# Moving one time chunk of the state read-out from the Vector engine to ScalarE and GpSimd, with new semaphores and a reused convolution scratch

A Trainium2 kernel in raw Bass, reviewed for correctness before it was run.

## The reference

~~~python
import numpy as np
import jax
import jax.numpy as jnp
def _softmax(x, axis=-1):
    return jax.nn.softmax(x, axis=axis)
def _gelu(x):
    return jax.nn.gelu(x, approximate=True)
def _silu(x):
    return jax.nn.silu(x)
def _sigmoid(x):
    return jax.nn.sigmoid(x)
def _layernorm(x, axis=-1, eps=1e-05):
    m = jnp.mean(x, axis=axis, keepdims=True)
    v = jnp.var(x, axis=axis, keepdims=True)
    return (x - m) / jnp.sqrt(v + eps)
def _scatter_add(tgt, idx, src, axis=0):
    return tgt.at[idx].add(src)
def _segment_sum(src, seg, n):
    return jax.ops.segment_sum(src, seg, n)
kernel_name = 'mk_recurrent_d1_jaxref_r8_84aeb4'
def setup_inputs(seed: int=0):
    np.random.seed(seed)
    _w = jnp.asarray
    def _L0_attn_setup():
        import jax, jax.numpy as jnp
        import numpy as np
        H = 512
        D = 1024
        N = 16
        K = 4
        R = 32
        BATCH = 1
        L = 256
        EPS = 1e-06
        def _rmsnorm(x, w):
            return x * jax.lax.rsqrt(jnp.mean(x * x, axis=-1, keepdims=True) + EPS) * w
        key = jax.random.key(seed)
        ks = jax.random.split(key, 10)
        s = 0.02
        return {'hidden_states': jax.random.normal(ks[0], (BATCH, L, H), jnp.float32), 'W_in': jax.random.normal(ks[1], (2 * D, H), jnp.float32) * s, 'conv_w': jax.random.normal(ks[2], (D, K), jnp.float32) * s, 'conv_b': jax.random.normal(ks[3], (D,), jnp.float32) * s, 'Wx': jax.random.normal(ks[4], (R + 2 * N, D), jnp.float32) * s, 'dt_ln_w': jnp.ones((R,), jnp.float32), 'b_ln_w': jnp.ones((N,), jnp.float32), 'c_ln_w': jnp.ones((N,), jnp.float32), 'Wdt': jax.random.normal(ks[5], (D, R), jnp.float32) * s, 'dt_bias': jax.random.normal(ks[6], (D,), jnp.float32) * s, 'A': -jnp.exp(jax.random.normal(ks[7], (D, N), jnp.float32) * 0.5), 'D_param': jnp.ones((D,), jnp.float32), 'W_out': jax.random.normal(ks[8], (H, D), jnp.float32) * s}
    _L0_attn_in = _L0_attn_setup()
    def _L0_ffn_setup():
        import jax, jax.numpy as jnp
        import numpy as np
        HIDDEN = 512
        INTER = 1376
        key = jax.random.key(seed)
        k0, k1, k2, k3 = jax.random.split(key, 4)
        scale_h = 1.0 / np.sqrt(HIDDEN)
        scale_i = 1.0 / np.sqrt(INTER)
        return {'x': jax.random.normal(k0, (4, 32, HIDDEN), dtype=jnp.float32), 'w_gate': jax.random.normal(k1, (INTER, HIDDEN), dtype=jnp.float32) * scale_h, 'w_up': jax.random.normal(k2, (INTER, HIDDEN), dtype=jnp.float32) * scale_h, 'w_down': jax.random.normal(k3, (HIDDEN, INTER), dtype=jnp.float32) * scale_i}
    _L0_ffn_in = _L0_ffn_setup()
    _d = {'L0_attn_hidden_states': _L0_attn_in['hidden_states'], 'L0_attn_W_in': _L0_attn_in['W_in'], 'L0_attn_conv_w': _L0_attn_in['conv_w'], 'L0_attn_conv_b': _L0_attn_in['conv_b'], 'L0_attn_Wx': _L0_attn_in['Wx'], 'L0_attn_dt_ln_w': _L0_attn_in['dt_ln_w'], 'L0_attn_b_ln_w': _L0_attn_in['b_ln_w'], 'L0_attn_c_ln_w': _L0_attn_in['c_ln_w'], 'L0_attn_Wdt': _L0_attn_in['Wdt'], 'L0_attn_dt_bias': _L0_attn_in['dt_bias'], 'L0_attn_A': _L0_attn_in['A'], 'L0_attn_D_param': _L0_attn_in['D_param'], 'L0_attn_W_out': _L0_attn_in['W_out'], 'L0_ffn_w_gate': _L0_ffn_in['w_gate'], 'L0_ffn_w_up': _L0_ffn_in['w_up'], 'L0_ffn_w_down': _L0_ffn_in['w_down']}
    _x0 = _d['L0_attn_hidden_states']
    _d['L0_attn_hidden_states'] = jax.random.normal(jax.random.fold_in(jax.random.key(seed), 1), (4, 512, 512), dtype=_x0.dtype)
    del _x0
    return _d
def reference(L0_attn_hidden_states, L0_attn_W_in, L0_attn_conv_w, L0_attn_conv_b, L0_attn_Wx, L0_attn_dt_ln_w, L0_attn_b_ln_w, L0_attn_c_ln_w, L0_attn_Wdt, L0_attn_dt_bias, L0_attn_A, L0_attn_D_param, L0_attn_W_out, L0_ffn_w_gate, L0_ffn_w_up, L0_ffn_w_down):
    def _L0_attn_ref(hidden_states, W_in, conv_w, conv_b, Wx, dt_ln_w, b_ln_w, c_ln_w, Wdt, dt_bias, A, D_param, W_out):
        import jax, jax.numpy as jnp
        import numpy as np
        H = 512
        D = 1024
        N = 16
        K = 4
        R = 32
        BATCH = 1
        L = 256
        EPS = 1e-06
        def _rmsnorm(x, w):
            return x * jax.lax.rsqrt(jnp.mean(x * x, axis=-1, keepdims=True) + EPS) * w
        proj = hidden_states @ W_in.T
        u, gate = jnp.split(proj, 2, axis=-1)
        x = jnp.transpose(u, (0, 2, 1))
        x = jax.lax.conv_general_dilated(x, conv_w[:, None, :], window_strides=(1,), padding=[(K - 1, 0)], dimension_numbers=('NCH', 'OIH', 'NCH'), feature_group_count=D)
        u = jax.nn.silu(jnp.transpose(x, (0, 2, 1)) + conv_b)
        ssm_p = u @ Wx.T
        dt, Bm, Cm = jnp.split(ssm_p, [R, R + N], axis=-1)
        dt = _rmsnorm(dt, dt_ln_w)
        Bm = _rmsnorm(Bm, b_ln_w)
        Cm = _rmsnorm(Cm, c_ln_w)
        delta = jax.nn.softplus(dt @ Wdt.T + dt_bias)
        def step(state, xs):
            d_t, B_t, C_t, u_t = xs
            dA = jnp.exp(d_t[..., None] * A)
            state = dA * state + (d_t * u_t)[..., None] * B_t[:, None, :]
            y_t = jnp.einsum('bdn,bn->bd', state, C_t)
            return (state, y_t)
        init = jnp.zeros((hidden_states.shape[0], D, N), hidden_states.dtype)
        xs = (jnp.swapaxes(delta, 0, 1), jnp.swapaxes(Bm, 0, 1), jnp.swapaxes(Cm, 0, 1), jnp.swapaxes(u, 0, 1))
        _, ys = jax.lax.scan(step, init, xs)
        y = jnp.swapaxes(ys, 0, 1) + u * D_param
        y = y * jax.nn.silu(gate)
        return y @ W_out.T
    def _L0_ffn_ref(x, w_gate, w_up, w_down):
        import jax, jax.numpy as jnp
        import numpy as np
        HIDDEN = 512
        INTER = 1376
        gate = jax.nn.silu(jnp.einsum('bsh,ih->bsi', x, w_gate))
        up = jnp.einsum('bsh,ih->bsi', x, w_up)
        return jnp.einsum('bsi,hi->bsh', gate * up, w_down)
    x = L0_attn_hidden_states
    xn = _layernorm(x, axis=-1)
    s = _L0_attn_ref(xn, L0_attn_W_in, L0_attn_conv_w, L0_attn_conv_b, L0_attn_Wx, L0_attn_dt_ln_w, L0_attn_b_ln_w, L0_attn_c_ln_w, L0_attn_Wdt, L0_attn_dt_bias, L0_attn_A, L0_attn_D_param, L0_attn_W_out)
    g = _silu(_L0_ffn_ref(xn, L0_ffn_w_gate, L0_ffn_w_up, L0_ffn_w_down))
    x = x + s * g
    return x
_drawn_inputs = setup_inputs
def setup_inputs(seed=0):
    import zlib
    import numpy as np
    out = dict(_drawn_inputs(seed))
    spreads = {'L0_attn_dt_ln_w': (1.0, 0.2),
     'L0_attn_b_ln_w': (1.0, 0.2),
     'L0_attn_c_ln_w': (1.0, 0.2),
     'L0_attn_D_param': (1.0, 0.2)}
    factors = {}
    for name, (base, spread) in spreads.items():
        noise = np.random.default_rng([zlib.crc32(name.encode()), seed]).standard_normal(out[name].shape)
        drawn = base * np.exp(spread * noise) if base else spread * noise
        out[name] = jnp.asarray(drawn.astype(out[name].dtype))
    for name, factor in factors.items():
        out[name] = (out[name] * factor).astype(out[name].dtype)
    return out
~~~

## The kernel before

This version passed the check below.

Parts that the change does not touch are left out, as marked.

~~~python
import numpy as np
import concourse.bass as bass
from concourse import mybir
from concourse.alu_op_type import AluOpType as ALU
from contextlib import ExitStack
NB, T, H, D, N, R, KC, I = 4, 512, 512, 1024, 16, 32, 4, 1376
P = 128
KH, KD, KI, TC = H // P, D // P, -(-I // P), T // P
HF = 2
JH = KD // HF
UNITS = N * HF
SLOTS = 2 * UNITS
SCANS = UNITS * JH
PAIRS = KD // 2
F = R + 2 * N
G = R + 1
FN = F + 1
LN_EPS, RMS_EPS = 1e-5, 1e-6
Z_MAX = 88.0
W_RING, HI_RING, B_RING, U_RING, H_BANKS = 2, 2, 2, 3, 2
FFN0, GATE1, OUT0, U0, DOWN0, GATE0 = 0, 11, 13, 17, 21, 27
ENTRIES = 29
TAIL_DOWN, TAIL_OUT = 29, 35
FIRST = [U0, U0 + 1, U0 + 2, U0 + 3, GATE0, GATE0 + 1]
LAST = list(range(OUT0 + 4)) + 2 * [TAIL_DOWN + d for d in range(6)] + [TAIL_OUT + o for o in range(4)]
N_SPLIT = 19
S_FFN, S_GATE1, S_XT, S_OUT, S_U, S_DOWN, S_GATE0 = 0, 22, 26, 27, 35, 43, 55
S_YB1, S_Z1, S_OT, S_YB0, S_SSM, S_DTT, S_Z0 = 1, 5, 36, 40, 48, 54, 57
S_TAIL_DOWN, S_TAIL_OUT = (36, 44), 53
def split_order():
    jobs = [(FFN0 + t, S_FFN + 2 * t) for t in range(KI)]
    jobs += [(GATE1 + e, S_GATE1 + 2 * e) for e in range(2)]
    jobs += [(U0 + e, S_U + 2 * e) for e in range(4)]
    jobs += [(GATE0 + e, S_GATE0 + 2 * e) for e in range(2)]
    return [(o, k, s) for o, (k, s) in enumerate(jobs)]
SPLITS = split_order()
HI_AT = {s + 1: (o, k) for o, k, s in SPLITS}
LO_AT = {s + 2: (o, k) for o, k, s in SPLITS}
ORDINAL = {k: o for o, k, s in SPLITS}
def dbu_buffer(s):
    return s % U_RING if s < SLOTS - 1 else 1
def dbu_free(s):
    before = max(r for r in range(s - SLOTS, s) if dbu_buffer(r % SLOTS) == dbu_buffer(s))
    return 2 * (before + 1)
def load_order(first, last):
    acts = [(2 * i + 0.5, "row", i) for i in range(UNITS - B_RING)]
    if not last:
        acts += [(SLOTS - 2.5, "b_rows", 0), (SLOTS - 1.5, "row", UNITS - 1)]
    used = [(s + 1.5, k) for o, k, s in SPLITS if first]
    if not first:
        used += [(S_OUT + 2 * e + 3.7, OUT0 + e) for e in range(4)]
    if last:
        used += [(S_TAIL_DOWN[m] + d + 2.7, U0 + 6 * m + d) for m in range(2) for d in range(6)]
        used += [(S_TAIL_OUT + 3.7, U0 + 12), (S_TAIL_OUT + 5.7, U0 + 13)]
# ... lines 55 to 70 left out
def build(nc, x, w_ring, w_x, w_dt, conv_w, conv_b, a_par, d_par, ln_w, ident_d, out):
    fp32 = mybir.dt.float32
    fp32r = mybir.dt.float32r
    ACT = mybir.ActivationFunctionType
    AX = mybir.AxisListType
    ctx = ExitStack()
    with ctx:
        def sb(name, shape, dtype=fp32):
            return ctx.enter_context(nc.sbuf_tensor("sb_" + name, shape, dtype))
        def ps(name):
            return ctx.enter_context(nc.psum_tensor(name, [P, T], fp32))
        def sem(name):
            return ctx.enter_context(nc.semaphore(name))
# ... lines 84 to 101 left out
        sgate = sb("sgate", [P, KD, T])
        ssm = sb("ssm", [P, TC, F])
        nrm = sb("nrm", [P, TC, FN])
        cs = sb("cs", [P, TC, N])
        dtB = sb("dtB", [G + N, T])
        bb = sb("bb", [P, B_RING, T])
        dBu = sb("dBu", [P, U_RING, 2, T])
        h = sb("h", [P, 2, JH, T])
        yT = sb("yT", [P, TC, D])
        cth = sb("cth", [P, 2, T])
        gT = sb("gT", [P, KH, T])
        xio = sb("xio", [P, TC, H])
        S = sb("S", [P, KI, T])
        stats = sb("stats", [P, TC, 6])
        mv = sb("mv", [P, 3, TC])
        rstd = sb("rstd", [P, 2, TC])
        ms = sb("ms", [P, 3, TC, 3])
        pj = [ps(f"pj{i}") for i in range(4)]
        dA = [ps(f"dA{i}") for i in range(2)]
        hT = [ps(f"hT{i}") for i in range(H_BANKS)]
        first_ssm_bank = hT + dA
        first_u_bank = [hT[0]] + pj + pj[:3]
        first_z_bank = hT + pj[2:]
        tail_bank = dA + hT
        w_cache = nc.dram_tensor("w_cache", [N_SPLIT, P, 2, 2, H], fp32, kind="Internal").ap()
        b_dram = nc.dram_tensor("b_rows", [N, T], fp32, kind="Internal").ap()
        const_in = sem("const_in")
        id_in = sem("id_in")
        x0_in = [sem(f"x0_in{t}") for t in range(TC)]
        init_done = sem("init_done")
# ... lines 132 to 167 left out
        sp_done = sem("sp_done")
        del_done = sem("del_done")
        v_done = sem("v_done")
        ud_done = sem("ud_done")
        dA_done = sem("dA_done")
        dBu_done = sem("dBu_done")
        scan_done = sem("scan_done")
        hT_ps = sem("hT_ps")
        y_done = sem("y_done")
        gt_ps = sem("gt_ps")
        gtt_done = sem("gtt_done")
        sg_done = sem("sg_done")
        fg_ps = sem("fg_ps")
        fu_ps = sem("fu_ps")
        fth_done = sem("fth_done")
        fs_done = sem("fs_done")
        f_done = sem("f_done")
        dn_ps = sem("dn_ps")
        gth_done = sem("gth_done")
        g_done = sem("g_done")
        yb_ps = sem("yb_ps")
        yu_done = sem("yu_done")
        yg_done = sem("yg_done")
# ... lines 191 to 199 left out
        N_CONST = 16 * (len(consts) + 1)
# ... lines 201 to 223 left out
        def _(sp):
# ... lines 225 to 239 left out
            for m in range(B_RING):
                row(m)
            def sequence(b, first, last):
                def used(k):
                    if last and k >= U0:
# ... lines 245 to 261 left out
                def from_cache(o):
                    c = b + 1 if o < 2 else b
                    if o < 2:
                        if first:
                            sp.wait_ge(wc_out[o], 16 * len(range(o, N_SPLIT, 2)))
                        sp.wait_ge(gt_ps, c * KD + 4 - 2 * o)
                    elif o < GATE1 + 2:
# ... lines 269 to 274 left out
                for what, k, after in load_order(first, last):
                    if after == "x_last":
                        sp.wait_ge(out_dma, b * 16)
                    if what == "row":
                        sp.wait_ge(dBu_done, b * SLOTS + 2 * k + 2)
                        row(k + B_RING)
                    elif what == "used":
# ... lines 282 to 284 left out
                    elif what == "b_rows":
                        sp.wait_ge(dBu_done, b * SLOTS + SLOTS - 1)
                        write_b(b + 1)
                        row(0)
# ... lines 289 to 297 left out
            for c in range(TC):
                sp.wait_ge(o_done, (NB - 1) * TC + c + 1)
                sp.dma_start(out[NB - 1, c * P:(c + 1) * P, :], xio[:, c, :]).then_inc(out_dma, 16)
            sp.wait_ge(out_dma, (NB - 1 + TC) * 16)
        @block.scalar
        def _(act):
            act.dma_start(ident[:, :], ident_d).then_inc(id_in, 16)
            for dst, src in consts:
                act.dma_start(dst[:], src).then_inc(const_in, 16)
            act.dma_start(lnw[:, :], ln_w.partition_broadcast(P)).then_inc(const_in, 16)
            nc.scalar.preload_act_table_set("exp_and_others")
            xT_bank = [pj[2], pj[3], pj[2], pj[3]]
            first_xT_bank = pj
            def round_x(c, k, bank):
                act.wait_ge(xT_ps, c * KH + k + 1)
                nc.scalar.copy(x_hi[:, k, :], bank[:, :]).then_inc(xh_done, 1)
            def round_w(slot, buf):
                nc.scalar.copy(w_hi[:, buf], ring[:, slot]).then_inc(hi_done, 1)
            def round_first(p):
                act.wait_ge(w_in[p % W_RING], 16 * (p // W_RING + 1))
# ... lines 318 to 333 left out
            def first_tap(c, j, bank):
# ... lines 335 to 338 left out
                nc.scalar.activation(un[:, j, :], bank[:, :], ACT.Identity, bias=cb[:, j:j + 1],
                                     scale=cw[:, j, KC - 1:KC]).then_inc(tap0_done, 1)
            def conv_tanh(c, j):
                act.wait_ge(tap_done, (c * KD + j + 1) * (KC - 1))
                if j >= 2:
                    act.wait_ge(u_done, c * KD + j - 1)
                nc.scalar.activation(cth[:, j % 2, :], un[:, j, :], ACT.Tanh).then_inc(th_done, 1)
            def conv_plus1(c, j):
                act.wait_ge(th_done, c * KD + j + 1)
                nc.scalar.activation(cth[:, j % 2, :], cth[:, j % 2, :], ACT.Copy, bias=1.0).then_inc(th1_done, 1)
            def copy_squares(t, p_ssm):
                nc.scalar.copy(ssm[:, t, :], p_ssm)
                nc.scalar.activation(nrm[:, t, 0:R], p_ssm[:, :, 0:R], ACT.Square)
                nc.scalar.activation(nrm[:, t, G:FN], p_ssm[:, :, R:F], ACT.Square).then_inc(sq_done, 1)
            def squares(c):
                act.wait_ge(ssm_ps, c + 1)
                act.wait_ge(cs_done, c)
                copy_squares(slice(0, TC), pj[3][:, 0:TC * F].rearrange("p (c f) -> p c f", f=F))
            def hand_dt(c, bank):
                act.wait_ge(dtT_ps, c + 1)
                if not (isinstance(c, int) and c == 0):
                    act.wait_ge(z_ps, c * KD)
                    act.wait_ge(b_out, c * 16)
                nc.scalar.copy(dtB[:, :], bank[0:G + N, :]).then_inc(dtT_done, 1)
            def softplus_exp(c, j, bank):
                act.wait_ge(z_ps, c * KD + j + 1)
                r = j % JH
                nc.scalar.activation(delta[:, j, :], bank[:, :], ACT.Relu)
                nc.scalar.activation(xio[:, r, :], bank[:, :], ACT.Abs).then_inc(za_done, 1)
                act.wait_ge(za_done, evacuated(c, j))
                nc.scalar.activation(xio[:, r, :], xio[:, r, :], ACT.Exp, scale=-1.0).then_inc(ze_done, 1)
            def softplus_log(c, j):
                act.wait_ge(ze_done, c * KD + j + 1)
                nc.scalar.activation(xio[:, j % JH, :], xio[:, j % JH, :], ACT.Ln, bias=1.0).then_inc(sp_done, 1)
            def gate_tanh(c, j, bank):
                act.wait_ge(gt_ps, c * KD + j + 1)
                nc.scalar.activation(sgate[:, j, :], bank[:, :], ACT.Tanh, scale=0.5).then_inc(gtt_done, 1)
            for p in range(HI_RING):
                round_first(p)
# ... lines 378 to 394 left out
            nc.scalar.preload_act_table_set("natural_log_exp_and_others")
            hand_dt(0, dA[0])
            for p in range(2):
                for j in (2 * p, 2 * p + 1):
                    act.wait_ge(z_ps, j + 1)
                    nc.scalar.activation(xio[:, j, :], first_z_bank[j][:, :], ACT.Exp).then_inc(ze_done, 1)
                for j in (2 * p, 2 * p + 1):
                    softplus_log(0, j)
            gate_tanh(0, 1, pj[1])
            def sequence(b, first, last):
                def decay(s):
                    hf = s // UNITS
                    for e in range(2):
                        g = 2 * s + e
                        n, j = g // JH % N, hf * JH + g % JH
                        if n == 0 and e == 0:
                            act.wait_ge(del_done, b * PAIRS + j // 2 + 1)
                        if not (first and g < 2):
                            act.wait_ge(scan_done, b * SCANS + g - 1)
                        nc.scalar.activation(dA[g % 2][:, :], delta[:, j, :], ACT.Exp,
                                             scale=apar[:, j, n:n + 1]).then_inc(dA_done, 1)
                def side(s):
                    if first and s < 2:
                        gate_tanh(0, s + 2, pj[s])
                    t = (s - S_FFN - 4) // 2
                    if s % 2 == 0 and 0 <= t < KI:
                        act.wait_ge(fg_ps, b * KI + t + 1)
                        if not first:
                            act.wait_ge(dn_ps, b * 3 * KH)
                        nc.scalar.activation(S[:, t, :], pj[2 * t % 3][:, :], ACT.Tanh, scale=0.5).then_inc(fth_done, 1)
                    j = s - S_Z1 - 3 + JH
                    if JH <= j < KD:
# ... lines 427 to 441 left out
                    if 0 <= p < PAIRS:
                        if p == 0 and not first:
                            act.wait_ge(op_ps, b * KH)
                        for j in (2 * p, 2 * p + 1):
                            nc.scalar.activation(u[:, j, :], un[:, j, :], ACT.Copy,
                                                 scale=dpar[:, j:j + 1]).then_inc(ud_done, 1)
                    if last:
                        if s in (S_TAIL_DOWN[0] + 9, S_TAIL_DOWN[1] + 9):
# ... lines 450 to 452 left out
                            for c in (2 * m, 2 * m + 1):
                                nc.scalar.activation(gT[:, c, :], pj[c][:, :], ACT.Tanh, scale=0.5).then_inc(gth_done, 1)
                        return
                    j = s - S_U - 4
# ... lines 457 to 463 left out
                    if (s - S_DOWN) % 3 == 0 and 0 <= e < KH:
                        act.wait_ge(dn_ps, b * 3 * KH + 3 * e + 3)
                        if e == 0 and not first:
                            act.wait_ge(oT_ps, b * TC)
                        nc.scalar.activation(gT[:, e, :], pj[(e + 1) % 2][:, :], ACT.Tanh, scale=0.5).then_inc(gth_done, 1)
                    if s == S_SSM + 5:
                        squares(b + 1)
# ... lines 471 to 476 left out
                        gate_tanh(b + 1, j, pj[(2, 1, 0, 2)[j]])
                    j = s - S_Z0 - 3
                    if 0 <= j < JH:
                        if j == 0 and not first:
                            act.wait_ge(out_dma, b * 16)
                        softplus_exp(b + 1, j, pj[3])
                    if s in (S_Z0 + 5, S_Z0 + 6):
                        for j in (0, 1) if s == S_Z0 + 5 else (2, 3):
                            softplus_log(b + 1, j)
                for s in range(SLOTS):
                    decay(s)
                    side(s)
                    if s in HI_AT and first:
                        round_entry(b, *HI_AT[s])
            sequences(act, sequence)
        @block.gpsimd
        def _(pool):
            pool.wait_ge(init_done, 2)
            def power_ln(c):
                pool.wait_ge(ln_var, c + 1)
                nc.gpsimd.tensor_tensor(rstd[:, 1, :], rstd[:, 0, :], half[:, 0:TC], ALU.pow).then_inc(ln_rstd, 1)
            def power_rms(c):
                pool.wait_ge(mse_done, (c + 1) * 2)
                nc.gpsimd.tensor_tensor(ms[:, 2].rearrange("p c g -> p (c g)"), ms[:, 1].rearrange("p c g -> p (c g)"),
                                        half[:, :], ALU.pow).then_inc(rms_done, 1)
            def rest_w(slot, buf, count):
                pool.wait_ge(hi_done, count)
                nc.gpsimd.tensor_tensor(w_lo[:, buf], ring[:, slot], w_hi[:, buf].bitcast(fp32),
                                        ALU.subtract).then_inc(lo_done, 1)
            def conv_silu(c, j):
                pool.wait_ge(th1_done, c * KD + j + 1)
                nc.gpsimd.tensor_tensor(un[:, j, :], cth[:, j % 2, :], un[:, j, :], ALU.mult).then_inc(u_done, 1)
            def step_size(c, p):
                pool.wait_ge(sp_done, c * KD + 2 * p + 2)
                pair = slice(2 * p, 2 * p + 2)
                nc.gpsimd.tensor_tensor(delta[:, pair, :], delta[:, pair, :], xio[:, slice(2 * (p % 2), 2 * (p % 2) + 2), :],
                                        ALU.add).then_inc(del_done, 1)
            def inputs(c, p):
                pool.wait_ge(del_done, c * PAIRS + p + 1)
                pair = slice(2 * p, 2 * p + 2)
                nc.gpsimd.tensor_tensor(v[:, pair, :], delta[:, pair, :], un[:, pair, :], ALU.mult).then_inc(v_done, 1)
            def times_gate(b, j):
                pool.wait_ge(yu_done, b * KD + j + 1)
                nc.gpsimd.tensor_tensor(u[:, j, :], u[:, j, :], sgate[:, j, :], ALU.mult).then_inc(yg_done, 1)
            power_ln(0)
            for p in range(HI_RING):
                rest_w(p % W_RING, p % HI_RING, p + 1)
            for j in range(KD):
                p = j // 2 + HI_RING
                if j % 2 == 0 and p < len(FIRST):
                    rest_w(p % W_RING, p % HI_RING, p + 1)
                conv_silu(0, j)
            power_rms(0)
            inputs(0, 0)
            def sequence(b, first, last):
                for s in range(SLOTS):
                    i, hf = s // 2, s // UNITS
                    j = hf * JH + 2 * (s % 2)
                    if s % 2 == 0:
                        pool.wait_ge(b_in[i % B_RING], b * 16 * (UNITS // B_RING) + 16 * (i // B_RING + 1))
                    if s % UNITS < 2:
                        pool.wait_ge(v_done, b * PAIRS + j // 2 + 1)
                    if not (first and dbu_free(s) <= 0):
                        pool.wait_ge(scan_done, b * SCANS + dbu_free(s))
                    nc.gpsimd.tensor_tensor(dBu[:, dbu_buffer(s), :, :], v[:, j:j + 2, :],
                                            bb[:, i % B_RING, :].unsqueeze(1).to_broadcast([P, 2, T]),
                                            ALU.mult).then_inc(dBu_done, 1)
                    if s == 0:
                        if not first:
                            step_size(b, 1)
                        inputs(b, 1)
                    if s in LO_AT and first:
                        o, k = LO_AT[s]
                        rest_w(k % W_RING, o % HI_RING, split(k))
                    j = s - S_YB1 - 7 + JH
                    if JH <= j < KD and not first:
                        times_gate(b - 1, j)
                    if s == 14:
                        step_size(b, 2)
                    if s == 16:
                        inputs(b, 2)
                    if s == 18:
                        step_size(b, 3)
                    if s == 20:
                        inputs(b, 3)
                    if s == 24 and not last:
                        power_ln(b + 1)
                    j = s - S_YB0 - 11
                    if 0 <= j < JH:
                        times_gate(b, j)
                    if last:
                        continue
                    j = s - S_U - 8
                    if 0 <= j < KD:
                        conv_silu(b + 1, j)
                    if s == S_DTT + 1:
                        power_rms(b + 1)
                    if s == SLOTS - 1:
                        step_size(b + 1, 0)
                        inputs(b + 1, 0)
            sequences(pool, sequence)
            for j in range(JH, KD):
                times_gate(NB - 1, j)
        @block.vector
        def _(dve):
            nc.vector.memset(half[:, :], -0.5).then_inc(init_done, 1)
            nc.vector.memset(nrm[:, :, R:G], 1.0).then_inc(init_done, 1)
            xT_bank = [pj[2], pj[3], pj[2], pj[3]]
            def ln_stats(c, t):
                if isinstance(c, int) and c == 0:
                    dve.wait_ge(x0_in[t], 16)
                elif t == 0:
                    dve.wait_ge(x_in, c * 16)
                nc.vector.bn_stats(stats[:, t, :], xio[:, t, :]).then_inc(ln_stat, 1)
            def ln_variance(c):
                dve.wait_ge(ln_stat, (c + 1) * TC)
                nc.vector.tensor_tensor(mv[:, 0, :], stats[:, :, 1], stats[:, :, 4], ALU.add).then_inc(ln_aggr, 1)
                nc.vector.tensor_tensor(mv[:, 1, :], stats[:, :, 1], stats[:, :, 4], ALU.subtract).then_inc(ln_aggr, 1)
                nc.vector.tensor_tensor(mv[:, 2, :], stats[:, :, 2], stats[:, :, 5], ALU.add).then_inc(ln_aggr, 1)
                dve.wait_ge(ln_aggr, c * 6 + 3)
                nc.vector.tensor_scalar(mv[:, 0, :], mv[:, 0, :], 0.5, None, ALU.mult).then_inc(ln_aggr, 1)
                nc.vector.tensor_tensor(mv[:, 1, :], mv[:, 1, :], mv[:, 1, :], ALU.mult).then_inc(ln_aggr, 1)
                nc.vector.tensor_scalar(mv[:, 2, :], mv[:, 2, :], 1.0 / H, LN_EPS, ALU.mult, ALU.add).then_inc(ln_aggr, 1)
                dve.wait_ge(ln_aggr, c * 6 + 6)
                nc.vector.scalar_tensor_tensor(out=rstd[:, 0, :], in0=mv[:, 1, :], scalar=0.25, in1=mv[:, 2, :],
                                               op0=ALU.mult, op1=ALU.add).then_inc(ln_var, 1)
            def ln_apply(c, t):
                if t == 0:
# ... lines 605 to 611 left out
            def taps(c, j, bank):
                acc = un[:, j, :]
                for k in range(1, KC):
# ... lines 615 to 618 left out
                    nc.vector.scalar_tensor_tensor(
                        out=acc[:, k:T], in0=bank[:, 0:T - k], scalar=cw[:, j, KC - 1 - k:KC - k],
                        in1=acc[:, k:T], op0=ALU.mult, op1=ALU.add).then_inc(tap_done, 1)
            def rms_squares(c):
                dve.wait_ge(sq_done, c + TC)
                nc.vector.tensor_reduce(ms[:, 0, :, 0:1], nrm[:, :, 0:R], AX.X, ALU.add).then_inc(ms_done, 1)
                nc.vector.tensor_reduce(ms[:, 0, :, 1:3], nrm[:, :, G:FN].rearrange("p c (g n) -> p c g n", n=N),
                                        AX.X, ALU.add).then_inc(ms_done, 1)
                dve.wait_ge(ms_done, (c + 1) * 2)
                nc.vector.tensor_scalar(ms[:, 1, :, 0:1], ms[:, 0, :, 0:1], 1.0 / R, RMS_EPS, ALU.mult, ALU.add).then_inc(mse_done, 1)
                nc.vector.tensor_scalar(ms[:, 1, :, 1:3], ms[:, 0, :, 1:3], 1.0 / N, RMS_EPS, ALU.mult, ALU.add).then_inc(mse_done, 1)
            def rms_apply(c):
                dve.wait_ge(rms_done, c + 1)
# ... lines 632 to 638 left out
                nc.vector.tensor_tensor(nrm[:, :, 0:R], ssm[:, :, 0:R], w[:, :, 0:R].to_broadcast([P, TC, R]),
                                        ALU.mult).then_inc(nrm_done, 1)
                nc.vector.tensor_tensor(nrm[:, :, G:FN], ssm[:, :, R:F], w[:, :, R:F].to_broadcast([P, TC, 2 * N]),
                                        ALU.mult).then_inc(nrm_done, 1)
            def hand_c(c):
                dve.wait_ge(nrm_done, (c + 1) * 2)
                nc.vector.tensor_copy(cs[:, :, :], nrm[:, :, G + N:FN]).then_inc(cs_done, 1)
            def gate_silu(c, j, bank):
                dve.wait_ge(gtt_done, c * KD + j + 1)
                nc.vector.scalar_tensor_tensor(out=sgate[:, j, :], in0=sgate[:, j, :], scalar=1.0, in1=bank[:, :],
                                               op0=ALU.add, op1=ALU.mult).then_inc(sg_done, 1)
            def add_ud(b, j, bank):
                dve.wait_ge(yb_ps, b * KD + j + 1)
                dve.wait_ge(ud_done, b * KD + j + 1)
                nc.vector.tensor_tensor(u[:, j, :], u[:, j, :], bank[:, :], ALU.add).then_inc(yu_done, 1)
            def scale_g(t, bank):
                nc.vector.scalar_tensor_tensor(out=gT[:, t, :], in0=bank[:, :], scalar=0.25, in1=gT[:, t, :],
                                               op0=ALU.mult, op1=ALU.mult).then_inc(og_done, 1)
            def ffn_silu(b, t, bank):
                dve.wait_ge(gth_done, b * KH + t + 1)
                nc.vector.scalar_tensor_tensor(out=gT[:, t, :], in0=gT[:, t, :], scalar=1.0, in1=bank[:, :],
                                               op0=ALU.add, op1=ALU.mult).then_inc(g_done, 1)
            for t in range(TC):
                ln_stats(0, t)
# ... lines 663 to 684 left out
            def sequence(b, first, last):
                def add_state(c_b, i, c):
                    n, hf = i % N, i // N
                    y = yT[:, c, hf * JH * P:(hf + 1) * JH * P]
                    cn = cs[:, c, n:n + 1]
                    dve.wait_ge(hT_ps, c_b * UNITS * TC + i * TC + c + 1)
                    if n == 0:
                        dve.wait_ge(cs_done, c_b + 1)
                        nc.vector.tensor_scalar(y, hT[c % H_BANKS][:, :], cn, None, ALU.mult).then_inc(y_done, 1)
                    else:
                        dve.wait_ge(y_done, c_b * UNITS * TC + (i - 1) * TC + c + 1)
                        nc.vector.scalar_tensor_tensor(out=y, in0=hT[c % H_BANKS][:, :], scalar=cn, in1=y,
                                                       op0=ALU.mult, op1=ALU.add).then_inc(y_done, 1)
                def side(s):
                    if first and 1 <= s < 3:
                        gate_silu(0, s + 1, pj[s - 1])
                    if s == 1 and not first:
                        dve.wait_ge(y_done, b * UNITS * TC)
                        hand_c(b)
                    j = s - S_YB1 - 2 + JH
                    if JH <= j < KD and not first:
                        add_ud(b - 1, j, pj[3])
                    t = (s - S_FFN - 4) // 2
                    if 0 <= t < KI and s % 2 == 0:
                        dve.wait_ge(fth_done, b * KI + t + 1)
                        nc.vector.scalar_tensor_tensor(out=S[:, t, :], in0=S[:, t, :], scalar=1.0, in1=pj[2 * t % 3][:, :],
                                                       op0=ALU.add, op1=ALU.mult).then_inc(fs_done, 1)
                    if 0 <= t < KI and s % 2 == 1:
                        dve.wait_ge(fu_ps, b * KI + t + 1)
# ... lines 714 to 737 left out
                    if 0 <= c < TC and not first:
                        if c == 0:
                            dve.wait_ge(xr_in, b * 16)
                        dve.wait_ge(oT_ps, (b - 1) * TC + c + 1)
                        nc.vector.tensor_tensor(xio[:, c, :], xio[:, c, :], pj[3][:, :], ALU.add).then_inc(o_done, 1)
                    j = s - S_YB0 - 2
                    if 0 <= j < JH:
# ... lines 745 to 764 left out
                for s in range(SLOTS):
                    i, part = s // 2, s % 2
                    dve.wait_ge(dBu_done, b * SLOTS + s + 1)
                    for e in range(2):
                        g = 2 * s + e
                        dve.wait_ge(dA_done, b * SCANS + g + 1)
                        nc.vector.tensor_tensor_scan(h[:, i % 2, 2 * part + e, :], dA[g % 2][:, :], dBu[:, dbu_buffer(s), e, :],
                                                     0.0, ALU.mult, ALU.add).then_inc(scan_done, 1)
                    for c in (2 * part, 2 * part + 1):
                        if i > 0:
                            add_state(b, i - 1, c)
                        elif not first:
                            add_state(b - 1, UNITS - 1, c)
                    side(s)
            sequences(dve, sequence)
            b = NB - 1
            for c in range(TC):
                i = UNITS - 1
                dve.wait_ge(hT_ps, b * UNITS * TC + i * TC + c + 1)
                dve.wait_ge(y_done, b * UNITS * TC + (i - 1) * TC + c + 1)
                y = yT[:, c, JH * P:D]
                nc.vector.scalar_tensor_tensor(out=y, in0=hT[c % H_BANKS][:, :], scalar=cs[:, c, N - 1:N], in1=y,
                                               op0=ALU.mult, op1=ALU.add).then_inc(y_done, 1)
            for j in range(JH, KD):
                add_ud(b, j, tail_bank[j - JH])
            for c in range(TC):
                dve.wait_ge(last_ps, c + 1)
                scale_g(c, pj[c])
                if c == 0:
                    dve.wait_ge(xr_in, NB * 16)
                dve.wait_ge(og_done, b * TC + c + 1)
                nc.vector.tensor_tensor(xio[:, c, :], gT[:, c, :], xio[:, c, :], ALU.add).then_inc(o_done, 1)
        @block.tensor
        def _(pe):
# ... lines 799 to 804 left out
            def first_from_x(bank):
# ... lines 806 to 816 left out
                done.then_inc(u_ps, 1)
            def from_x(bank, buf, part, ready, new_x=None):
                hi, lo = w_hi[:, buf, part], w_lo[:, buf, part]
                products = [(w, xs, kk) for w, xs in ((lo, x_hi), (hi, x_lo), (hi, x_hi)) for kk in range(KH)]
# ... lines 821 to 825 left out
                done.then_inc(ready, 1)
            def to_ssm(dst, t, j):
                return nc.tensor.matmul(dst, un[:, j, t * P:(t + 1) * P], wx[:, j, :], start=(j == 0), stop=(j == KD - 1))
            def transpose_dt(c, bank):
                pe.wait_ge(nrm_done, (c + 1) * 2)
                for t in range(TC):
                    done = nc.tensor.matmul(bank[0:G + N, t * P:(t + 1) * P], nrm[:, t, 0:G + N], ident[:, :],
# ... lines 833 to 876 left out
            def sequence(b, first, last):
                def weights(k):
# ... lines 879 to 882 left out
                    else:
                        pe.wait_ge(w_in[k % W_RING], loaded(b, k))
                def y_back(c_b, j, bank):
                    for c in range(TC):
                        done = nc.tensor.transpose(bank[:, c * P:(c + 1) * P], yT[:, c, j * P:(j + 1) * P], ident[:, :])
                    done.then_inc(yb_ps, 1)
                def misc(s):
                    j = s - S_YB1 + JH
                    if JH <= j < KD and not first:
                        if j == JH:
                            pe.wait_ge(y_done, b * UNITS * TC)
                            pe.wait_ge(za_done, evacuated(b, JH - 1))
                        else:
                            pe.wait_ge(yu_done, (b - 1) * KD + j)
                        y_back(b - 1, j, pj[3])
                    j = s - S_Z1 + JH
                    if JH <= j < KD:
                        if j > JH:
                            pe.wait_ge(za_done, evacuated(b, j - 1))
                        elif first:
                            pe.wait_ge(del_done, 2)
                        else:
# ... lines 905 to 924 left out
                                pe.wait_ge(xT_done, (b + 2) * KH)
                        for e in range(KH):
                            done = nc.tensor.transpose(pj[3][:, e * P:(e + 1) * P], gT[:, e, c * P:(c + 1) * P], ident[:, :])
                        done.then_inc(oT_ps, 1)
                    j = s - S_YB0
                    if 0 <= j < JH:
                        if j > 0:
                            pe.wait_ge(yu_done, b * KD + j)
                        else:
                            pe.wait_ge(y_done, b * UNITS * TC + N * TC)
                            if first:
                                pe.wait_ge(xT_done, (b + 2) * KH)
                            else:
                                pe.wait_ge(o_done, b * TC)
                        y_back(b, j, pj[3])
                    if last:
                        return
                    if s in (S_SSM, S_SSM + 1):
                        if s == S_SSM:
# ... lines 944 to 1058 left out
                            done.then_inc(tail_ps, 1)
                    j = s - S_TAIL_OUT
                    if 0 <= j < JH:
                        tail_out(b, j)
                for s in range(SLOTS):
                    i, part = s // 2, s % 2
                    if part == 0:
                        pe.wait_ge(scan_done, b * SCANS + (i + 1) * JH)
                    for c in (2 * part, 2 * part + 1):
                        if not (first and i == 0 and c < 2):
                            pe.wait_ge(y_done, b * UNITS * TC + i * TC + c - 1)
                        for j in range(JH):
                            done = nc.tensor.transpose(hT[c % H_BANKS][:, j * P:(j + 1) * P], h[:, i % 2, j, c * P:(c + 1) * P],
                                                       ident[:, :])
                        done.then_inc(hT_ps, 1)
                    misc(s)
                    column(s)
            def tail_weights(b, j):
                k = U0 + 12 + j // 2
                if j % 2 == 0:
# ... lines 1079 to 1081 left out
            def tail_out(b, j):
                w = tail_weights(b, j)
                if j == 0:
                    pe.wait_ge(g_done, (b + 1) * TC)
                for c in range(TC):
                    done = nc.tensor.matmul(pj[c][:, :], u[:, j, c * P:(c + 1) * P], w, start=(j == 0), stop=False)
                if j in (1, 3):
                    done.then_inc(tail_ps, 1)
            sequences(pe, sequence)
            b = NB - 1
            for c in range(TC):
                pe.wait_ge(y_done, b * UNITS * TC + (UNITS - 1) * TC + c + 1)
                for j in (JH, JH + 1):
                    done = nc.tensor.transpose(tail_bank[j - JH][:, c * P:(c + 1) * P], yT[:, c, j * P:(j + 1) * P], ident[:, :])
                    if c == TC - 1:
                        done.then_inc(yb_ps, 1)
            for j in (JH + 2, JH + 3):
                for c in range(TC):
                    done = nc.tensor.transpose(tail_bank[j - JH][:, c * P:(c + 1) * P], yT[:, c, j * P:(j + 1) * P], ident[:, :])
                done.then_inc(yb_ps, 1)
            for j in range(JH, KD - 2):
                tail_out(b, j)
# ... lines 1104 to 1108 left out
def kernel(**inputs):
# ... lines 1110 to 1151 left out
    for name in arrays:
        arrays[name] = np.ascontiguousarray(arrays[name])
        args.append(nc.dram_tensor(name, arrays[name].shape, mybir.dt.float32, kind="ExternalInput").ap())
    out = nc.dram_tensor("out", (NB, T, H), mybir.dt.float32, kind="ExternalOutput").ap()
# ... lines 1156 to 1159 left out
~~~

## The change

The Vector engine carries both the scans and every multiply-add of the transposed state into `yT`. This change gives time chunk 0 of each unit to other engines: ScalarE scales the PSUM tile by `cs_act` into a two-deep `part` buffer, or straight into `yT` for the first state, and GpSimd adds `part` into `yT`. `OFF`, `OFF_ADDS`, `ON` and `done_by` recompute the semaphore counts, with `ev_done`, `yp_done` and `csa_done` as the new signals. The SBUF for `part` comes from placing `cth` over `v[:, 0:2]`, which is idle while the next sequence's convolution runs.

~~~diff
--- before.py
+++ after.py
@@ -36,8 +36,15 @@
 SPLITS = split_order()
 HI_AT = {s + 1: (o, k) for o, k, s in SPLITS}
 LO_AT = {s + 2: (o, k) for o, k, s in SPLITS}
 ORDINAL = {k: o for o, k, s in SPLITS}
+def handed_over(u):
+    return (0,)
+OFF = [(u, c) for u in range(UNITS) for c in handed_over(u)]
+OFF_ADDS = [(u, c) for u, c in OFF if u % N > 0]
+ON = [(u, c) for u in range(UNITS) for c in range(TC) if (u, c) not in OFF]
+def done_by(acts, u, c):
+    return len([a for a in acts if a <= (u, c)])
 def dbu_buffer(s):
     return s % U_RING if s < SLOTS - 1 else 1
 def dbu_free(s):
     before = max(r for r in range(s - SLOTS, s) if dbu_buffer(r % SLOTS) == dbu_buffer(s))
@@ -107,9 +114,10 @@
         bb = sb("bb", [P, B_RING, T])
         dBu = sb("dBu", [P, U_RING, 2, T])
         h = sb("h", [P, 2, JH, T])
         yT = sb("yT", [P, TC, D])
-        cth = sb("cth", [P, 2, T])
+        part = sb("part", [P, 2, H])
+        cs_act = sb("cs_act", [P, TC, N])
         gT = sb("gT", [P, KH, T])
         xio = sb("xio", [P, TC, H])
         S = sb("S", [P, KI, T])
         stats = sb("stats", [P, TC, 6])
@@ -118,8 +126,9 @@
         ms = sb("ms", [P, 3, TC, 3])
         pj = [ps(f"pj{i}") for i in range(4)]
         dA = [ps(f"dA{i}") for i in range(2)]
         hT = [ps(f"hT{i}") for i in range(H_BANKS)]
+        cth = v[:, 0:2]
         first_ssm_bank = hT + dA
         first_u_bank = [hT[0]] + pj + pj[:3]
         first_z_bank = hT + pj[2:]
         tail_bank = dA + hT
@@ -173,8 +182,11 @@
         dBu_done = sem("dBu_done")
         scan_done = sem("scan_done")
         hT_ps = sem("hT_ps")
         y_done = sem("y_done")
+        ev_done = sem("ev_done")
+        yp_done = sem("yp_done")
+        csa_done = sem("csa_done")
         gt_ps = sem("gt_ps")
         gtt_done = sem("gtt_done")
         sg_done = sem("sg_done")
         fg_ps = sem("fg_ps")
@@ -352,8 +364,9 @@
                 nc.scalar.activation(nrm[:, t, G:FN], p_ssm[:, :, R:F], ACT.Square).then_inc(sq_done, 1)
             def squares(c):
                 act.wait_ge(ssm_ps, c + 1)
                 act.wait_ge(cs_done, c)
+                act.wait_ge(csa_done, c)
                 copy_squares(slice(0, TC), pj[3][:, 0:TC * F].rearrange("p (c f) -> p c f", f=F))
             def hand_dt(c, bank):
                 act.wait_ge(dtT_ps, c + 1)
                 if not (isinstance(c, int) and c == 0):
@@ -400,8 +413,11 @@
                     nc.scalar.activation(xio[:, j, :], first_z_bank[j][:, :], ACT.Exp).then_inc(ze_done, 1)
                 for j in (2 * p, 2 * p + 1):
                     softplus_log(0, j)
             gate_tanh(0, 1, pj[1])
+            act.wait_ge(nrm_done, 2)
+            nc.scalar.copy(cs_act[:, :, :], nrm[:, :, G + N:FN]).then_inc(csa_done, 1)
+            act.wait_ge(csa_done, 1)
             def sequence(b, first, last):
                 def decay(s):
                     hf = s // UNITS
                     for e in range(2):
@@ -482,11 +498,34 @@
                         softplus_exp(b + 1, j, pj[3])
                     if s in (S_Z0 + 5, S_Z0 + 6):
                         for j in (0, 1) if s == S_Z0 + 5 else (2, 3):
                             softplus_log(b + 1, j)
+                def take_state(c_b, i, c, no_first):
+                    hf, n = i // N, i % N
+                    act.wait_ge(hT_ps, c_b * UNITS * TC + i * TC + c + 1)
+                    if n == 0:
+                        if not no_first:
+                            act.wait_ge(yb_ps, (c_b - 1) * KD + (hf + 1) * JH)
+                        dst = yT[:, c, hf * JH * P:(hf + 1) * JH * P]
+                    else:
+                        q = OFF_ADDS.index((i, c))
+                        if not (no_first and q < 2):
+                            act.wait_ge(yp_done, c_b * len(OFF_ADDS) + q - 1)
+                        dst = part[:, q % 2, :]
+                    nc.scalar.activation(dst, hT[c % H_BANKS][:, :], ACT.Copy, scale=cs_act[:, c, n:n + 1]).then_inc(ev_done, 1)
                 for s in range(SLOTS):
                     decay(s)
                     side(s)
+                    for i, c in OFF:
+                        if s == 2 * i + 2:
+                            take_state(b, i, c, first)
+                        elif s == 2 * i + 2 - SLOTS and not first:
+                            take_state(b - 1, i, c, False)
+                    if s == 1 and not first:
+                        act.wait_ge(nrm_done, (b + 1) * 2)
+                        act.wait_ge(ev_done, b * len(OFF))
+                        nc.scalar.copy(cs_act[:, :, :], nrm[:, :, G + N:FN]).then_inc(csa_done, 1)
+                        act.wait_ge(csa_done, b + 1)
                     if s in HI_AT and first:
                         round_entry(b, *HI_AT[s])
             sequences(act, sequence)
         @block.gpsimd
@@ -517,8 +556,16 @@
                 nc.gpsimd.tensor_tensor(v[:, pair, :], delta[:, pair, :], un[:, pair, :], ALU.mult).then_inc(v_done, 1)
             def times_gate(b, j):
                 pool.wait_ge(yu_done, b * KD + j + 1)
                 nc.gpsimd.tensor_tensor(u[:, j, :], u[:, j, :], sgate[:, j, :], ALU.mult).then_inc(yg_done, 1)
+            def add_part(c_b, i, c):
+                q, hf = OFF_ADDS.index((i, c)), i // N
+                pool.wait_ge(ev_done, c_b * len(OFF) + done_by(OFF, i, c))
+                before = [p for p in range(q) if OFF_ADDS[p][1] == c and OFF_ADDS[p][0] // N == hf]
+                if before:
+                    pool.wait_ge(yp_done, c_b * len(OFF_ADDS) + before[-1] + 1)
+                y = yT[:, c, hf * JH * P:(hf + 1) * JH * P]
+                nc.gpsimd.tensor_tensor(y, y, part[:, q % 2, :], ALU.add).then_inc(yp_done, 1)
             power_ln(0)
             for p in range(HI_RING):
                 rest_w(p % W_RING, p % HI_RING, p + 1)
             for j in range(KD):
@@ -547,8 +594,13 @@
                         inputs(b, 1)
                     if s in LO_AT and first:
                         o, k = LO_AT[s]
                         rest_w(k % W_RING, o % HI_RING, split(k))
+                    for m, c in OFF_ADDS:
+                        if s == 2 * m + 4:
+                            add_part(b, m, c)
+                        elif s == 2 * m + 4 - SLOTS and not first:
+                            add_part(b - 1, m, c)
                     j = s - S_YB1 - 7 + JH
                     if JH <= j < KD and not first:
                         times_gate(b - 1, j)
                     if s == 14:
@@ -574,8 +626,11 @@
                     if s == SLOTS - 1:
                         step_size(b + 1, 0)
                         inputs(b + 1, 0)
             sequences(pool, sequence)
+            for m, c in OFF_ADDS:
+                if SLOTS <= 2 * m + 4 and m < UNITS - 1:
+                    add_part(NB - 1, m, c)
             for j in range(JH, KD):
                 times_gate(NB - 1, j)
         @block.vector
         def _(dve):
@@ -691,16 +746,16 @@
                     if n == 0:
                         dve.wait_ge(cs_done, c_b + 1)
                         nc.vector.tensor_scalar(y, hT[c % H_BANKS][:, :], cn, None, ALU.mult).then_inc(y_done, 1)
                     else:
-                        dve.wait_ge(y_done, c_b * UNITS * TC + (i - 1) * TC + c + 1)
+                        dve.wait_ge(y_done, c_b * len(ON) + done_by(ON, i - 1, c))
                         nc.vector.scalar_tensor_tensor(out=y, in0=hT[c % H_BANKS][:, :], scalar=cn, in1=y,
                                                        op0=ALU.mult, op1=ALU.add).then_inc(y_done, 1)
                 def side(s):
                     if first and 1 <= s < 3:
                         gate_silu(0, s + 1, pj[s - 1])
                     if s == 1 and not first:
-                        dve.wait_ge(y_done, b * UNITS * TC)
+                        dve.wait_ge(y_done, b * len(ON))
                         hand_c(b)
                     j = s - S_YB1 - 2 + JH
                     if JH <= j < KD and not first:
                         add_ud(b - 1, j, pj[3])
@@ -770,19 +825,22 @@
                         dve.wait_ge(dA_done, b * SCANS + g + 1)
                         nc.vector.tensor_tensor_scan(h[:, i % 2, 2 * part + e, :], dA[g % 2][:, :], dBu[:, dbu_buffer(s), e, :],
                                                      0.0, ALU.mult, ALU.add).then_inc(scan_done, 1)
                     for c in (2 * part, 2 * part + 1):
-                        if i > 0:
+                        if i > 0 and (i - 1, c) in ON:
                             add_state(b, i - 1, c)
-                        elif not first:
+                        elif i == 0 and not first and (UNITS - 1, c) in ON:
                             add_state(b - 1, UNITS - 1, c)
                     side(s)
             sequences(dve, sequence)
             b = NB - 1
             for c in range(TC):
                 i = UNITS - 1
                 dve.wait_ge(hT_ps, b * UNITS * TC + i * TC + c + 1)
-                dve.wait_ge(y_done, b * UNITS * TC + (i - 1) * TC + c + 1)
+                if (i - 1, c) in ON:
+                    dve.wait_ge(y_done, b * len(ON) + done_by(ON, i - 1, c))
+                else:
+                    dve.wait_ge(yp_done, (b + 1) * len(OFF_ADDS) - len(handed_over(i)) - len(handed_over(i - 1)) + done_by([(i - 1, d) for d in handed_over(i - 1)], i - 1, c))
                 y = yT[:, c, JH * P:D]
                 nc.vector.scalar_tensor_tensor(out=y, in0=hT[c % H_BANKS][:, :], scalar=cs[:, c, N - 1:N], in1=y,
                                                op0=ALU.mult, op1=ALU.add).then_inc(y_done, 1)
             for j in range(JH, KD):
@@ -889,9 +947,10 @@
                 def misc(s):
                     j = s - S_YB1 + JH
                     if JH <= j < KD and not first:
                         if j == JH:
-                            pe.wait_ge(y_done, b * UNITS * TC)
+                            pe.wait_ge(y_done, b * len(ON))
+                            pe.wait_ge(yp_done, b * len(OFF_ADDS))
                             pe.wait_ge(za_done, evacuated(b, JH - 1))
                         else:
                             pe.wait_ge(yu_done, (b - 1) * KD + j)
                         y_back(b - 1, j, pj[3])
@@ -930,9 +989,10 @@
                     if 0 <= j < JH:
                         if j > 0:
                             pe.wait_ge(yu_done, b * KD + j)
                         else:
-                            pe.wait_ge(y_done, b * UNITS * TC + N * TC)
+                            pe.wait_ge(y_done, b * len(ON) + done_by(ON, N - 1, TC))
+                            pe.wait_ge(yp_done, b * len(OFF_ADDS) + done_by(OFF_ADDS, N - 1, TC))
                             if first:
                                 pe.wait_ge(xT_done, (b + 2) * KH)
                             else:
                                 pe.wait_ge(o_done, b * TC)
@@ -1064,10 +1124,16 @@
                     i, part = s // 2, s % 2
                     if part == 0:
                         pe.wait_ge(scan_done, b * SCANS + (i + 1) * JH)
                     for c in (2 * part, 2 * part + 1):
-                        if not (first and i == 0 and c < 2):
-                            pe.wait_ge(y_done, b * UNITS * TC + i * TC + c - 1)
+                        before = (i, c - H_BANKS) if c >= H_BANKS else (i - 1, c + TC - H_BANKS)
+                        if not first or before[0] >= 0:
+                            if last and before[0] == UNITS - 1:
+                                pe.wait_ge(y_done, b * len(ON) + done_by(ON, UNITS - 2, TC) + before[1] + 1)
+                            elif before in ON or (UNITS - 1, before[1]) in ON and before[0] < 0:
+                                pe.wait_ge(y_done, b * len(ON) + (done_by(ON, *before) if before[0] >= 0 else done_by(ON, UNITS - 1, before[1]) - len(ON)))
+                            else:
+                                pe.wait_ge(ev_done, b * len(OFF) + (done_by(OFF, *before) if before[0] >= 0 else done_by(OFF, UNITS - 1, before[1]) - len(OFF)))
                         for j in range(JH):
                             done = nc.tensor.transpose(hT[c % H_BANKS][:, j * P:(j + 1) * P], h[:, i % 2, j, c * P:(c + 1) * P],
                                                        ident[:, :])
                         done.then_inc(hT_ps, 1)
@@ -1089,9 +1155,9 @@
                     done.then_inc(tail_ps, 1)
             sequences(pe, sequence)
             b = NB - 1
             for c in range(TC):
-                pe.wait_ge(y_done, b * UNITS * TC + (UNITS - 1) * TC + c + 1)
+                pe.wait_ge(y_done, b * len(ON) + done_by(ON, UNITS - 2, TC) + c + 1)
                 for j in (JH, JH + 1):
                     done = nc.tensor.transpose(tail_bank[j - JH][:, c * P:(c + 1) * P], yT[:, c, j * P:(j + 1) * P], ident[:, :])
                     if c == TC - 1:
                         done.then_inc(yb_ps, 1)
~~~

## The check

The check is the build for the chip, then a run in the instruction-level simulator with its race detector on. The run must end, and the outputs must be finite and agree with the reference within bounds. The ways it can end:

A. it passes
B. a data race: two accesses to the same memory (SBUF, PSUM or DRAM) that nothing orders, a PSUM bank conflict among them
C. a semaphore race: a wait that different increments can meet, or an increment or clear that is not ordered with a wait and can change what the wait sees
D. deadlock or hang: instructions wait on each other for ever, whether the build finds the cycle, the simulator stops, or the run times out
E. NaN or inf turns up in an output or on the way
F. wrong values: finite, but they differ from the reference by more than the check allows
G. a read of memory that was never written or still holds another tile's data, or an access out of bounds
H. the build refuses the kernel: no space, an operand or instruction that the hardware rules do not allow, or a check of the builder such as low-precision accumulation
I. the chip stops the program with an error

## The review, before the run

**Counts.** `OFF` has 32 entries, `OFF_ADDS` 30 (units 0 and 16 are plain writes) and `ON` 96. Per sequence, `ev_done` rises by 32, `yp_done` by 30 and `y_done` by 96. Each has one incrementing engine. In the last sequence ScalarE stops at unit 30 and the Vector tail does all four chunks of unit 31, so `y_done` ends at `b*96 + 97`. PE's special case asks for 93 + 1 and 93 + 2, then 93 + c + 1. The tail's chunk-0 wait is `(b+1)*30 - 1 - 1 + 1 = b*30 + 29`, exactly the adds through unit 30. GpSimd's tail loop issues that add before `times_gate`.

**PSUM banks hT.** Bank 0 alternates (i,0), read by ScalarE, and (i,2), read by Vector.
- PE's c=2 waits for `ev_done >= b*32 + i + 1`, which is `take_state(i)`.
- PE's c=0 waits for `y_done` of (i-1,2). At i=0 that is `b*96 + 95 - 96`, the right predecessor.
- Bank 1 stays with Vector, at `3i` for c=1 and `3i + 1` for c=3.

No two engines can meet on one bank.

**part.** The write for add q waits for `yp_done >= c_b*30 + q - 1`, so add q-2 on the same half has finished. Across sequences, q=0 needs `b*30 - 1` (old add 28, same parity) and q=1 needs `b*30`.

**yT chunk 0.**
- ScalarE's first write waits for `yb_ps` at `(c_b-1)*8 + 4` or `+ 8`, after PE has read the old half.
- GpSimd waits for `ev_done`, then for its own previous `yp_done`.
- `y_back` waits for `b*30 + 15` for the first half and `b*30` for the previous sequence's second half.

**cs_act.** It is rewritten at slot 1 after `ev_done >= b*32`, so unit 31's read at slot 0 is over. Its readers follow `csa_done`. `nrm` is overwritten in `squares` only after `csa_done`.

**cth over v[:, 0:2].** GpSimd last reads that pair at slot 30. The next convolution starts at slot 39. `conv_tanh` waits on `tap_done`, and Vector issues those taps after waiting for `dBu_done` past slot 30. `inputs(b+1, 0)` rewrites the pair at slot 63, after `conv_silu` 7 at slot 50. Its `del_done` wait chains back through softplus, dt and ssm to the convolution.

**Deadlock.** This deserves the least trust, because `column` is mostly hidden.
- PE slot 2i+1 now needs ScalarE to finish `side(2i+2)`. An even ScalarE slot must therefore not wait on PE work from the slot just before it.
- The visible distances are larger: z is 3 slots. PE's z at slot 6 waits for ScalarE's slot 8, whose FFN tanh precedes the softplus, so the gate matmul must come before PE slot 6. That puts the FFN distance at 3 or more.
- In the other direction, `take_state(i)` at slot 2i+2 needs only the transposes at the head of PE slot 2i. Through it, a PE odd slot p would hang only by waiting on ScalarE's `take_state` of slot p+3 or on what follows it. The z evacuation waits are p+2.
- GpSimd's add at slot s needs ScalarE slot s-2. `take_state` at slot 2i+2 needs a GpSimd add from slot 2i or earlier.
- At the sequence boundary, PE `misc(1)` needs GpSimd slot 2, which needs ScalarE slot 0, which needs PE slot 62 of the sequence before. No cycle.
- `round_entry` comes after `take_state`, but PE needs it only one slot ahead.

**Same-engine ordering.** The Trainium skill's GPSIMD Engine Reference and VectorE pages say program order is not enough for dependent data. The `yp_done`, `csa_done` and `y_done` waits cover each such pair.

**Shapes and rules.** Both destinations are [128, 512], matching `hT`. GpSimd touches only SBUF. `ACT.Copy` with a per-partition scale is already used for `u`.

**Space.** `part` takes the bytes `cth` had, and `cs_act` adds 256 bytes per partition. A rough sum of the buffers comes near 222 KiB of the 224 KiB in the Trainium skill's SBUF page. That is tight but fits; some sizes are hidden.

**Numerics.** Same products, same order of sums in fp32.

Remaining doubt: hidden uses of `y_done` or `v`, hidden column distances, and SBUF room.

A 82%, B 4%, C 1%, D 6%, E 1%, F 2%, G 1%, H 3%, I 0%

Forecast: A

## The result

The version passed the check. It also gave the right result on a Trainium2 chip.

## An earlier try

An earlier version of this change deadlocked:

~~~text
DeadlockException: Deadlock detected!
simulate(): machine quiescent with 44 timeline(s) still parked — deadlock:
  core 0 I-12484: parked on DeviceAcquire { device: Engine { engine: PE, component: WAIT_STAGE }, role: OTHER, parts: DeviceParts { mask: 65535, mode: 0 } }
  core 0 I-12484: parked on SemWait { wait: SyncWait { sync_type: semaphore, id: 156, ant_name: Some("ev_done"), wait_mode: sem_ge_imm, wait_value: Some(128), wait_reg: None }, receive_overhead_ns: 29 }
  core 0 I-12485: parked on DeviceAcquire { device: Engine { engine: PE, component: WAIT_STAGE }, role: OTHER, parts: DeviceParts { mask: 65535, mode: 0 } }
  core 0 I-12486: parked on DeviceAcquire { device: Engine { engine: PE, component: WAIT_STAGE }, role: OTHER, parts: DeviceParts { mask: 65535, mode: 0 } }
  core 0 I-12487: parked on DeviceAcquire { device: Engine { engine: PE, component: WAIT_STAGE }, role: OTHER, parts: DeviceParts { mask: 65535, mode: 0 } }
  core 0 I-12489: parked on DeviceAcquire { device: Engine { engine: PE, component: WAIT_STAGE }, role: OTHER, parts: DeviceParts { mask: 65535, mode: 0 } }
[cut]
~~~

From that version to this one:

~~~diff
--- before.py
+++ after.py
@@ -1121,19 +1121,21 @@
                     if 0 <= j < JH:
                         tail_out(b, j)
                 for s in range(SLOTS):
                     i, part = s // 2, s % 2
                     if part == 0:
                         pe.wait_ge(scan_done, b * SCANS + (i + 1) * JH)
                     for c in (2 * part, 2 * part + 1):
                         before = (i, c - H_BANKS) if c >= H_BANKS else (i - 1, c + TC - H_BANKS)
                         if not first or before[0] >= 0:
-                            if before in ON or (UNITS - 1, before[1]) in ON and before[0] < 0:
+                            if last and before[0] == UNITS - 1:
+                                pe.wait_ge(y_done, b * len(ON) + done_by(ON, UNITS - 2, TC) + before[1] + 1)
+                            elif before in ON or (UNITS - 1, before[1]) in ON and before[0] < 0:
                                 pe.wait_ge(y_done, b * len(ON) + (done_by(ON, *before) if before[0] >= 0 else done_by(ON, UNITS - 1, before[1]) - len(ON)))
                             else:
                                 pe.wait_ge(ev_done, b * len(OFF) + (done_by(OFF, *before) if before[0] >= 0 else done_by(OFF, UNITS - 1, before[1]) - len(OFF)))
                         for j in range(JH):
                             done = nc.tensor.transpose(hT[c % H_BANKS][:, j * P:(j + 1) * P], h[:, i % 2, j, c * P:(c + 1) * P],
                                                        ident[:, :])
                         done.then_inc(hT_ps, 1)
                     misc(s)
                     column(s)
~~~

## Which parts matter

Each of these was run through the same check:

- the change without its part at lines 893 to 1093 (from `pe.wait_ge(y_done, b * UNITS * TC)`) of the kernel before: failed with a data race ("PsumBankConflict: PSUM bank conflict (core 0): PE WRITE(hT0) and the earlier Activation READ(hT0) both use PSUM bank 6, partitions 0-31, and nothing orders them: the earlier instruction is Activation instruction #76 and engine PE is only synchronized with Activation instructions through #75. Two engines may not access one 2048-byte PSUM bank within the same 32-partition quadrant at the same time, reads included and whether or not their bytes overlap (here partitions 0-127 on Activation and 0-127 on PE): the bank is one single-ported RAM per partition and")

## Why

**The bank handover to PE decides the result.** Bank `hT[0]` now has two readers: ScalarE for chunk 0 and Vector for chunk 2. PE must therefore know each reader's access complete before the overwrite that follows it; here it waits on a different semaphore for each overwrite, the last unit apart.
- For c=2 the previous tile is (i,0), in `OFF`. PE waits for `ev_done` at `b*32 + i + 1`, the increment on that very `take_state`.
- For c=0 it waits for `y_done` through (i-1,2).
- At i=0 of a later sequence the value is `b*96 - 1`, which is the previous sequence's (31,2).

**The run with the PE part left out shows why.** The old line was `pe.wait_ge(y_done, b * UNITS * TC + i * TC + c - 1)`.
- At b=0, i=0, c=2 it asks for `y_done >= 1`. With chunk 0 gone from Vector, the first increment belongs to (0,1), a read of the other bank.
- Vector issues that add in slot 2, after scans that wait on ScalarE's `decay(2)`. `take_state(0, 0)` comes after `decay(2)` on ScalarE, so nothing covers it. This fits the tool's words, "only synchronized with Activation instructions through #75".
- The later write at (1,0) is covered indirectly: it waits for eight scans, and those need `decay(3)`, which follows `take_state(0, 0)`.
- By count, the old line would next hang at (1,1): it asks for 4, and only 3 increments exist by then. Not run.

**The last unit is an exception, and the earlier try shows it.**
- The parked value 128 is `3*32 + 32`: PE at unit 31, c=2, of the last sequence.
- On ScalarE, unit 31 is due at slot 64, outside `range(SLOTS)`, or at slot 0 of a next sequence, which does not exist. So `ev_done` stops at 127.
- Vector's tail reads that tile instead. Its c=0 and c=1 adds can run, and its c=2 add then waits for `hT_ps` from the parked PE.
- The fix waits for `done_by(ON, UNITS - 2, TC) + before[1] + 1`, that is `288 + 93 + 1` for c=2 and `288 + 93 + 2` for c=3.
- For c=3 the earlier form gave `288 + 94`, which the tail's c=0 add already meets. That would have let PE overwrite (31,1) too early. PE never got that far; not run.

**Other places, by reading.**
- `part`: write q waits for `yp_done` through add q-2, the same half of the buffer. With q=0 this is `b*30 - 1`, old add 28.
- `yT` chunk 0: add q waits for its `ev_done` and, except for the first add of a half, for the previous add of that half. PE's `y_back` waits for `b*30 + 15` or `b*30`. Vector's tail waits for `b*30 + 29`, which GpSimd's tail loop reaches with m=30.
- `cs_act`: its rewrite waits for `ev_done >= b*32`, so unit 31's read is over. `squares` waits for `csa_done` before `nrm` changes.
- `cth` over `v[:, 0:2]`: GpSimd's last read is slot 30 and its last `conv_silu` slot 50. `inputs(b + 1, 0)` comes at slot 63. The ordering of the first ScalarE write runs through `tap_done`, partly in lines left out.

**Not settled.** All four PE pieces were left out together, and the run stopped at `hT0`. The new `yp_done` waits in `misc`, the `csa_done` wait and the `cth` overlay were never removed on their own. Their need rests on reading; that they suffice rests on the clean run.

## On a chip

The chip run gave the right result, so little stays open beyond how the kernel behaves over repeated runs and other timings, which nothing shown covers. The Trainium skill's PSUM page says two engines meeting in one bank and quadrant raise an error, and a colliding reader mostly gets wrong data; that the handover of `hT` avoids this in any timing rests on the waits in the code.

## The review in hindsight

The forecast was right. The deciding step was counting the last sequence separately: "`y_done` ends at `b*96 + 97`. PE's special case asks for 93 + 1 and 93 + 2". That is the place where the earlier try hung. The bank-0 check, with `ev_done >= b*32 + i + 1` for c=2, is the one the left-out run confirms.

Two flaws are real but harmless here. The deadlock section says PE slot 2i+1 needs ScalarE's `side(2i+2)`, but it leaves out `decay(2i+2)`. That decay waits for `b*128 + 4i + 4` scans, so Vector's slot 2i+1 scans and `side(2i)` are in the loop as well. The visible `add_ud` distance of two slots does not close that loop; other distances are in lines left out, and there the clean run is the evidence.

The space line compares its rough 222 KiB with 224 KiB, although the same page gives about 208 KiB usable after the DMA scratch. Only the build settled it.

## What to carry to other kernels

When part of an engine's work moves to another engine, any wait on the old semaphore may change meaning: work out which instruction now makes the increment that meets it, and whether that instruction read the same PSUM bank. Count the final value of each new semaphore in the last trip of the outer loop, where work deferred to a next trip has no next trip. If a tail does that work on another engine, both the semaphore and the count in the consumer's wait must follow the tail's order.
